# A change to a kernel

A Trainium2 kernel in raw Bass. Each change is traced through the code before it is run; then its result is given, and at the end why.

## The inputs

From the reference program:

~~~python
kernel_name = 'mk_seq_preln_d1_jaxref_r8_f4f777'
_drawn_inputs = setup_inputs
def setup_inputs(seed: int=0):
    np.random.seed(seed)
    _w = jnp.asarray
    def _L0_attn_setup():
        import jax, jax.numpy as jnp
        import numpy as np
        import math
        D = 128
        H = 16
        HEAD_D = D // H
        T = 256
        B = 4
        key = jax.random.key(seed)
        k1, k2, k3 = jax.random.split(key, 3)
        x = jax.random.normal(k1, (B, T, D), dtype=jnp.float32)
        w_attn = jax.random.normal(k2, (D, D + 2 * HEAD_D), dtype=jnp.float32) * (1.0 / math.sqrt(D))
        w_proj = jax.random.normal(k3, (D, D), dtype=jnp.float32) * (1.0 / math.sqrt(D))
        return {'x': x, 'w_attn': w_attn, 'w_proj': w_proj}
    _L0_attn_in = _L0_attn_setup()
    def _L0_ffn_setup():
        import jax, jax.numpy as jnp
        import numpy as np
        DIM = 128
        HEADS = 8
        NUM_EXPERTS = 8192
        NUM_KEYS = 32
        DIM_KEY = 64
        TOPK = 16
        def _rmsnorm(v, g):
            scale = jnp.sqrt(jnp.asarray(v.shape[-1], v.dtype))
            n = jnp.maximum(jnp.linalg.norm(v, axis=-1, keepdims=True), 1e-12)
            return v / n * g * scale
        key = jax.random.key(seed)
        ks = jax.random.split(key, 6)
        B, N = (2, 64)
        x = jax.random.normal(ks[0], (B, N, DIM), dtype=jnp.float32)
        gamma = jnp.ones((DIM,), dtype=jnp.float32)
        wq = jax.random.normal(ks[1], (2 * HEADS * DIM_KEY, DIM), dtype=jnp.float32) * 0.02
        keys = jax.random.normal(ks[2], (HEADS, NUM_KEYS, 2, DIM_KEY), dtype=jnp.float32) * 0.02
        table_down = jax.random.normal(ks[3], (NUM_EXPERTS, DIM), dtype=jnp.float32) * 0.02
        table_up = jax.random.normal(ks[4], (NUM_EXPERTS, DIM), dtype=jnp.float32) * 0.02
        return {'x': x, 'gamma': gamma, 'wq': wq, 'keys': keys, 'table_down': table_down, 'table_up': table_up}
    _L0_ffn_in = _L0_ffn_setup()
    _d = {'L0_attn_x': _L0_attn_in['x'], 'L0_attn_w_attn': _L0_attn_in['w_attn'], 'L0_attn_w_proj': _L0_attn_in['w_proj'], 'L0_ffn_gamma': _L0_ffn_in['gamma'], 'L0_ffn_wq': _L0_ffn_in['wq'], 'L0_ffn_keys': _L0_ffn_in['keys'], 'L0_ffn_table_down': _L0_ffn_in['table_down'], 'L0_ffn_table_up': _L0_ffn_in['table_up']}
    _x0 = _d['L0_attn_x']
    _d['L0_attn_x'] = jax.random.normal(jax.random.fold_in(jax.random.key(seed), 1), (16, 256, 128), dtype=_x0.dtype)
    del _x0
    return _d
def setup_inputs(seed=0):
    import zlib
    import numpy as np
    out = dict(_drawn_inputs(seed))
    spreads = {'L0_ffn_gamma': (1.0, 0.6)}
    factors = {'L0_ffn_wq': 8.0, 'L0_ffn_keys': 8.0, 'L0_ffn_table_down': 8.0, 'L0_ffn_table_up': 8.0}
    for name, (base, spread) in spreads.items():
        noise = np.random.default_rng([zlib.crc32(name.encode()), seed]).standard_normal(out[name].shape)
        drawn = base * np.exp(spread * noise) if base else spread * noise
        out[name] = jnp.asarray(drawn.astype(out[name].dtype))
    for name, factor in factors.items():
        out[name] = (out[name] * factor).astype(out[name].dtype)
    return out
~~~

## The kernel

This version passes the check below. Parts that the changes do not touch are left out, as marked.

~~~python
import concourse.bass as bass
from concourse import mybir
from contextlib import ExitStack
FP32 = mybir.dt.float32
BF16 = mybir.dt.bfloat16
FP16 = mybir.dt.float16
ALU = mybir.AluOpType
ACT = mybir.ActivationFunctionType
AX = mybir.AxisListType
P = 128
BATCHES, T, D = 16, 256, 128
TILES = T // P
H, HD = 16, 8
FH, KEYS, DK = 8, 32, 64
EXPERTS = KEYS * KEYS
CH = EXPERTS // P
TOPK = 16
LISTS = 2 * FH
LN_EPS = 1e-5
MASKED = -float(2 ** 100)
LOWEST = -3.0e38
SIM_PEAK = float(2 ** 15)
Q_PIECE = (0, 0, 0, 1, 1, 2)
K_PIECE = (0, 1, 2, 0, 1, 0)
STACK = len(Q_PIECE) * HD
PAIR_BLOCKS = ((0, 1, 16), (1, 1, 8), (2, 2, 5), (4, 4, 3), (8, 8, 1))
PAIRS = sum(na * nb for _, na, nb in PAIR_BLOCKS)
BANK = 512
MAX_STEPS = 12
def later(batch):
    return not isinstance(batch, int) or batch > 0
def held(eng, value):
    return value if isinstance(value, int) else eng.to_reg(value)
def build(nc, x, w_attn, w_proj, gamma, wq, keys, down, up, consts, out):
    ctx = ExitStack()
    with ctx:
        def sb(name, shape, dt=FP32):
            return ctx.enter_context(nc.sbuf_tensor(name, shape, dt))
        raised = {}
        def signal(name, per_batch=1):
            sem = ctx.enter_context(nc.semaphore(name))
            raised[sem] = per_batch
            return sem
        def at(sem, batch, n):
            return batch * raised[sem] + n
        def every(sem, batch):
            return at(sem, batch, raised[sem])
        y_scratch = nc.dram_tensor("y_scratch", (2 * HD, H, T), FP32, kind="Internal").ap()
        q_scratch = nc.dram_tensor("q_scratch", (P, 3, T), BF16, kind="Internal").ap()
        SEL = P + 4 * BANK + T
        ident = sb("ident", [P, P])
        cb = sb("cb", [P, SEL], BF16)
        ident_bf = cb[:, 0:P]
        mask_q0 = cb[:, P:P + BANK]
        mask_q1 = cb[:, P + BANK:P + 2 * BANK]
        mask_t0 = cb[:, P + 2 * BANK:P + 3 * BANK]
        mask_t1 = cb[:, P + 3 * BANK:P + 4 * BANK]
        ones_row = cb[0:1, P + 4 * BANK:SEL]
        ident_h = sb("ident_h", [P, P], FP16)
        sel = sb("sel", [P, EXPERTS], FP16)
        wa = sb("wa", [P, D + 2 * HD])
        wp = sb("wp", [P, D])
        gam = sb("gam", [P, 1])
        wkey = sb("wkey", [P, LISTS * KEYS])
        wdt = sb("wdt", [P, EXPERTS])
        wu = sb("wu", [P, CH, D])
        xin = sb("xin", [P, TILES, D])
# ... lines 68 to 77 left out
        q_stack = sb("q_stack", [STACK + 1, H, T], BF16)
        k_stack = sb("k_stack", [STACK + 1, T], BF16)
# ... lines 80 to 125 left out
        gated_t = sb("gated_t", [P, CH, T])
# ... lines 127 to 131 left out
        score = [ctx.enter_context(nc.psum_tensor(f"score{n}", [P, EXPERTS], FP32)) for n in range(2)]
        att = [ctx.enter_context(nc.psum_tensor(f"att{n}", [P, BANK], FP32)) for n in range(2)]
        misc = [ctx.enter_context(nc.psum_tensor(f"misc{n}", [P, BANK], FP32)) for n in range(2)]
# ... lines 135 to 163 left out
        att_scores = signal("att_scores", MAX_STEPS)
# ... lines 165 to 190 left out
        SELECT = 3 * LISTS + len(PAIR_BLOCKS) + 1 + 3 * FH + 1
# ... lines 192 to 197 left out
        cut_arg_made = signal("cut_arg_made", 2)
        cut_prob_made = signal("cut_prob_made", 2)
        scores_made = signal("scores_made", TILES * FH)
        prob_made = signal("prob_made", TILES * FH)
        prob_masked = signal("prob_masked", TILES * FH)
        acc_added = signal("acc_added", TILES * (FH - 1))
        x2_copied = signal("x2_copied")
        acc_tp = signal("acc_tp", 2)
        gated = signal("gated", 2)
        down_made = signal("down_made")
        fin_made = signal("fin_made")
        out_stored = signal("out_stored", 16)
        block = ctx.enter_context(nc.Block())
        def schedule(eng, prologue, iteration):
            prologue()
            iteration(0, d=False, f=True, a=True, p=True)
            with eng.Fori(1, BATCHES - 2) as i:
                iteration(i, d=True, f=True, a=True, p=True)
            iteration(BATCHES - 2, d=True, f=True, a=True, p=False)
            iteration(BATCHES - 1, d=True, f=True, a=False, p=False)
            iteration(BATCHES, d=True, f=False, a=False, p=False)
        @block.sync
        def _(eng):
# ... lines 221 to 234 left out
            def stack_pieces(b):
# ... lines 236 to 245 left out
                if later(b):
                    eng.wait_ge(att_scores, used)
                eng.wait_ge(scratch_in, stored)
                view = q_scratch.rearrange("(h d) s t -> s d h t", d=HD)
                for c in range(len(Q_PIECE)):
                    rows = slice(c * HD, (c + 1) * HD)
                    eng.dma_start(q_stack[rows, :, :], view[Q_PIECE[c]]).then_inc(stack_in, 16)
                    eng.dma_start(k_stack[rows, :],
                                  qk_piece[D - 2 * HD:D - HD, K_PIECE[c], T:2 * T]).then_inc(stack_in, 16)
            def place_max_row(b):
# ... lines 256 to 258 left out
                if later(b):
                    eng.wait_ge(att_scores, used)
                row = q_stack[STACK:STACK + 1, :, :].rearrange("o h (j t) -> o (h j) t", t=P)
                eng.dma_start(row, max_t[:, :]).then_inc(max_row_in, 16)
# ... lines 263 to 284 left out
            def prologue():
                load_x(0)
                eng.dma_start(consts_f, consts).then_inc(consts_in, 16)
                eng.dma_start(ident[:, :], consts[:, 0:P]).then_inc(consts_in, 16)
                for dst, src in ((wa[:, :], w_attn), (wp[:, :], w_proj), (gam[:, :], gamma),
                                 (wqs[:, :], wq.rearrange("k l d -> k (l d)")), (keyt[:, :], keys), (wdt[:, :], down),
                                 (wu[:, :, :], up.rearrange("(c p) d -> p c d", p=P))):
                    eng.dma_start(dst, src).then_inc(weights_in, 16)
                eng.wait_ge(setup_dve, 3)
                eng.dma_start(k_stack[STACK:STACK + 1, :], ones_row).then_inc(ones_in, 16)
                load_x(1)
                stack_pieces(0)
                load_residual(0)
                place_max_row(0)
                spread_weighed(0)
                stack_pieces(1)
            def iteration(i, d, f, a, p):
                if p:
                    load_x(i + 2)
                if a:
                    load_residual(i + 1)
                    place_max_row(i + 1)
                    spread_weighed(i + 1)
                if d:
                    store(i - 1)
                if p:
                    stack_pieces(i + 2)
# ... lines 312 to 314 left out
        def _(eng):
# ... lines 316 to 327 left out
            def scale(b):
                eng.wait_ge(ln2_step, every(ln2_step, b))
                if later(b):
                    eng.wait_ge(xn_made, at(xn_made, b, 0))
                eng.tensor_tensor(scale2[:, :], bounded[:, :], half_neg[:, :], ALU.pow).then_inc(scale2_made, 1)
            def sim_low_piece(b, j):
                eng.wait_ge(sim_high, at(sim_high, b, j + 1))
                if later(b):
                    eng.wait_ge(piece_tp, at(piece_tp, b, 0))
                v = sim[:, j, :].rearrange("p (h k) -> p h k", h=FH)
                eng.tensor_tensor(pieces[:, j, :, 1, :], v, pieces[:, j, :, 0, :],
                                  ALU.subtract).then_inc(sim_low, 1)
            def add_head(b, j, h):
                eng.wait_ge(prob_masked, at(prob_masked, b, j * FH + h + 1))
                if h == 1:
                    if later(b):
                        eng.wait_ge(acc_tp, at(acc_tp, b, 0))
                    so_far = prob[:, j * FH, :]
                else:
                    eng.wait_ge(acc_added, at(acc_added, b, j * (FH - 1) + h - 1))
                    so_far = acc[:, j, :]
                eng.tensor_tensor(acc[:, j, :], so_far, prob[:, j * FH + h, :], ALU.add).then_inc(acc_added, 1)
            def prologue():
                eng.memset(half_neg[:, :], -0.5).then_inc(setup_pool, 1)
                eng.memset(v_cols[:, :, :], 0.0).then_inc(setup_pool, 1)
                eng.memset(all_ones[:, :], 1.0).then_inc(setup_pool, 1)
                eng.wait_ge(setup_pool, 3)
                eng.memset(v_cols[:, :, HD:2 * HD], 1.0).then_inc(setup_pool, 1)
                rstd(0)
                rstd(1)
                qk_low_piece(0)
                eng.wait_ge(unit_step, 3)
                eng.tensor_tensor(unit_inv[:, :], unit[:, :], half_neg[:, 0:1], ALU.pow).then_inc(unit_step, 1)
                qk_low_piece(1)
                scale(0)
                sim_low_piece(0, 0)
                sim_low_piece(0, 1)
            def iteration(i, d, f, a, p):
                if p:
                    rstd(i + 2)
                if f:
                    for h in range(1, 5):
                        add_head(i, 0, h)
                if p:
                    qk_low_piece(i + 2)
                if f:
                    add_head(i, 0, 5)
                    add_head(i, 0, 6)
                if a:
                    scale(i + 1)
                if f:
                    add_head(i, 0, 7)
                    add_head(i, 1, 1)
                if a:
                    sim_low_piece(i + 1, 0)
                    sim_low_piece(i + 1, 1)
                if f:
                    for h in range(2, FH):
                        add_head(i, 1, h)
            schedule(eng, prologue, iteration)
        @block.scalar
        def _(eng):
            def xhat_back(b):
                eng.wait_ge(xhat_tp, every(xhat_tp, b))
                if later(b):
                    eng.wait_ge(v_made, at(v_made, b, 0))
                eng.activation(xhat_t[:, :], misc[0][:, 0:T], ACT.Copy).then_inc(xhat_t_made, 1)
            def qk_high_piece(b):
                eng.wait_ge(qk_made, every(qk_made, b))
                if later(b):
                    eng.wait_ge(stack_in, at(stack_in, b, 0))
                    eng.wait_ge(scratch_in, at(scratch_in, b, 0))
                eng.activation(qk_piece[:, 0, :], misc[1][:, :], ACT.Copy).then_inc(qk_high, 1)
            def qk_middle_piece(b):
                eng.wait_ge(qk_rest_made, every(qk_rest_made, b))
# ... lines 403 to 409 left out
            def copy_v(b):
                if later(b):
                    eng.wait_ge(av_made, at(av_made, b, 0))
                else:
                    eng.wait_ge(setup_pool, 4)
                eng.wait_ge(v_next_made, every(v_next_made, b))
                eng.activation(v_cols[:, :, 0:HD], v_next[:, :, :], ACT.Copy).then_inc(v_copied, 1)
            def max_scores_back(b, u):
                eng.wait_ge(max_scores, at(max_scores, b, u + 1))
                if u == 0 and later(b):
                    eng.wait_ge(max_step, at(max_step, b, 0))
                if u < 4:
                    dst = halves[0][:, 4 * u:4 * u + 4, 0, :]
                    src = att[u % 2][:, :].rearrange("p (h k) -> p h k", h=4)
                else:
                    dst = late_scores[:, 2 * (u - 4):2 * (u - 3), :].rearrange("p h k -> p (h k)")
                    src = att[u % 2][:, :]
                eng.activation(dst, src, ACT.Copy).then_inc(max_kept, 1)
            def max_back(b):
                eng.wait_ge(max_tp, every(max_tp, b))
                if later(b):
                    eng.wait_ge(max_row_in, at(max_row_in, b, 0))
                eng.activation(max_t[:, :], misc[0][0:H * TILES, 0:P], ACT.Copy).then_inc(max_t_made, 1)
            def att_exp(b, u):
                if u == 0 and later(b):
                    eng.wait_ge(av_made, at(av_made, b, 0))
                eng.wait_ge(att_scores, at(att_scores, b, u + 1))
                if u < 8:
                    dst = probs0[:, 2 * u:2 * u + 2, :].rearrange("p h t -> p (h t)")
# ... lines 439 to 452 left out
            def xn_back(b):
                eng.wait_ge(xn_tp, every(xn_tp, b))
                if later(b):
                    eng.wait_ge(hidden, at(hidden, b, 0))
                    eng.wait_ge(sim_made, at(sim_made, b, 0))
                eng.activation(xn_t[:, :], misc[0][:, 0:T], ACT.Copy).then_inc(xn_t_made, 1)
            def sim_back(b, j):
                eng.wait_ge(sim_made, at(sim_made, b, j + 1))
                if later(b):
                    eng.wait_ge(select_step, at(select_step, b, 0))
                    eng.wait_ge(sim_low, at(sim_low, b, 0))
                eng.activation(sim[:, j, :], misc[1 - j][:, :], ACT.Copy).then_inc(sim_kept, 1)
                eng.wait_ge(sim_kept, at(sim_kept, b, j + 1))
                if later(b):
                    eng.wait_ge(piece_tp, at(piece_tp, b, 0))
                v = sim[:, j, :].rearrange("p (h k) -> p h k", h=FH)
                eng.activation(pieces[:, j, :, 0, :], v, ACT.Copy).then_inc(sim_high, 1)
            def pieces_back(b, j):
                eng.wait_ge(piece_tp, at(piece_tp, b, j + 1))
                if later(b):
                    eng.wait_ge(scores_made, at(scores_made, b, 0))
                eng.activation(pieces_t[:, j, :, :].rearrange("p h t -> p (h t)"),
                               misc[j][:, :].bitcast(FP16), ACT.Copy).then_inc(piece_t_made, 1)
            def activate(b, n):
                eng.wait_ge(hidden, at(hidden, b, n + 1))
                if later(b):
                    eng.wait_ge(gated, at(gated, b, 0))
                eng.activation(act_t[:, 4 * n:4 * n + 4, :].rearrange("p c t -> p (c t)"),
                               score[n][:, :], ACT.Gelu).then_inc(act_made, 1)
            def best_exp(b, j):
                eng.wait_ge(shifted_made, at(shifted_made, b, j + 1))
                if not later(b):
                    eng.wait_ge(unit_step, 6)
                eng.activation(exps[:, j, :, :].rearrange("p h k -> p (h k)"),
                               shifted[:, j, :, :].rearrange("p h k -> p (h k)"), ACT.Exp,
                               scale=unit[:, :]).then_inc(exps_made, 1)
            def log_sum(b, j):
                eng.wait_ge(total_made, at(total_made, b, j + 1))
                eng.activation(log_total[:, j, :], total[:, j, :], ACT.Ln).then_inc(log_made, 1)
# ... lines 492 to 494 left out
            def pair_probs(b, j, h):
                g = j * FH + h
                eng.wait_ge(scores_made, at(scores_made, b, g + 1))
                if later(b):
                    eng.wait_ge(acc_added, at(acc_added, b - 1, j * (FH - 1) + max(h, 1)))
                elif g == 0:
                    eng.wait_ge(setup_dve, 3)
                    eng.wait_ge(norms_made, 1)
                eng.activation(prob[:, g, :], score[g % 2][:, :], ACT.Exp, bias=neg_lse[:, j, h:h + 1],
                               scale=unit[:, :]).then_inc(prob_made, 1)
# ... lines 505 to 514 left out
                for u in range(MAX_STEPS):
                    att_exp(0, u)
                weighed_back(0)
                qk_high_piece(1)
                v_back(1)
                qk_middle_piece(1)
                xn_back(0)
                sim_back(0, 0)
                sim_back(0, 1)
            def iteration(i, d, f, a, p):
                if a:
                    copy_v(i + 1)
                    for u in range(6):
                        max_scores_back(i + 1, u)
                if f:
                    pieces_back(i, 0)
                    pieces_back(i, 1)
                if a:
                    for u in range(6, MAX_STEPS):
                        max_scores_back(i + 1, u)
                if f:
                    best_exp(i, 0)
                    log_sum(i, 0)
                if a:
                    max_back(i + 1)
                if f:
                    threshold(i, 0)
                    pair_probs(i, 0, 0)
                    pair_probs(i, 0, 1)
                if a:
                    att_exp(i + 1, 0)
                    att_exp(i + 1, 1)
                if f:
# ... lines 548 to 585 left out
                    for h in range(3):
                        pair_probs(i, 1, h)
                if a:
                    xn_back(i + 1)
                if f:
                    pair_probs(i, 1, 3)
                    pair_probs(i, 1, 4)
                if a:
                    sim_back(i + 1, 0)
                    sim_back(i + 1, 1)
                if f:
                    for h in range(5, FH):
                        pair_probs(i, 1, h)
            schedule(eng, prologue, iteration)
        @block.vector
        def _(eng):
            def ln1(b):
                eng.wait_ge(x_in, every(x_in, b))
                for j in range(TILES):
                    eng.bn_stats(stat1[:, j, :], xin[:, j, :]).then_inc(ln1_step, 1)
                value = held(eng, at(ln1_step, b, TILES))
                if later(b):
                    eng.wait_ge(setup_dve, 1)
                eng.wait_ge(ln1_step, value)
                for j in range(TILES):
                    eng.bn_aggr(mv1[:, j, :], stat1[:, j, :]).then_inc(ln1_step, 1)
                eng.wait_ge(ln1_step, at(ln1_step, b, 2 * TILES))
                if later(b):
                    eng.wait_ge(rstd1_made, at(rstd1_made, b, 0))
                eng.tensor_scalar(ln_tmp[:, :], mv1[:, :, 1], LN_EPS, None, ALU.add).then_inc(ln1_step, 1)
            def make_xhat(b):
                eng.wait_ge(rstd1_made, every(rstd1_made, b))
                eng.wait_ge(ln1_step, every(ln1_step, b))
                if later(b):
                    eng.wait_ge(xhat_tp, at(xhat_tp, b, 0))
                for j in range(TILES):
                    eng.tensor_scalar(xhat[:, j, :], xin[:, j, :], mv1[:, j, 0:1], rstd1[:, j:j + 1],
                                      ALU.subtract, ALU.mult).then_inc(xhat_made, 1)
            def qk_remainder(b):
                eng.wait_ge(qk_high, every(qk_high, b))
                eng.wait_ge(qk_made, every(qk_made, b))
                if later(b):
                    eng.wait_ge(qk_low, at(qk_low, b, 0))
                eng.tensor_tensor(qk_rest[:, :], misc[1][:, :], qk_piece[:, 0, :],
                                  ALU.subtract).then_inc(qk_rest_made, 1)
            def fold_max(b, first, last):
# ... lines 632 to 646 left out
                eng.tensor_reduce(neg_max[:, :, :], halves[4][:, :, :, :], AX.X, ALU.max,
                                  negate=True).then_inc(max_step, 1)
            def make_y(b):
                if later(b):
                    eng.wait_ge(proj_made, at(proj_made, b, 0))
                eng.wait_ge(y_loaded, every(y_loaded, b))
                eng.reciprocal(y_t[:, :], y_in[:, 1, :]).then_inc(y_inverse, 1)
                eng.wait_ge(y_inverse, every(y_inverse, b))
                eng.tensor_tensor(y_t[:, :], y_in[:, 0, :], y_t[:, :], ALU.mult).then_inc(y_t_made, 1)
# ... lines 656 to 680 left out
            def make_xn(b):
                eng.wait_ge(scale2_made, every(scale2_made, b))
                eng.wait_ge(ln2_step, every(ln2_step, b))
                if later(b):
                    eng.wait_ge(xn_tp, at(xn_tp, b, 0))
                for j in range(TILES):
                    eng.tensor_scalar(xn[:, j, :], x2[:, j, :], mv2[:, j, 0:1], scale2[:, j:j + 1],
                                      ALU.subtract, ALU.mult).then_inc(xn_made, 1)
            def select(b, j):
                n = j * SELECT
                keys_of = [sim[:, j, l * KEYS:(l + 1) * KEYS] for l in range(LISTS)]
# ... lines 692 to 750 left out
            def sum_best(b, j):
                eng.wait_ge(exps_made, at(exps_made, b, j + 1))
                eng.tensor_reduce(total[:, j, :], exps[:, j, :, :], AX.X, ALU.add).then_inc(total_made, 1)
            def log_sum_exp(b, j):
                if later(b):
                    eng.wait_ge(prob_made, at(prob_made, b, 0))
                eng.wait_ge(log_made, at(log_made, b, j + 1))
                eng.scalar_tensor_tensor(neg_lse[:, j, :], best[:, j, :, 0], neg_unit[:, :],
                                         log_total[:, j, :], ALU.mult, ALU.subtract).then_inc(lse_step, 1)
                eng.wait_ge(select_step, at(select_step, b, (j + 1) * SELECT))
                eng.wait_ge(lse_step, at(lse_step, b, j + 1))
                eng.scalar_tensor_tensor(cut_arg[:, j, :], cut[:, j, :], unit[:, :],
                                         neg_lse[:, j, :], ALU.mult, ALU.add).then_inc(cut_arg_made, 1)
            def mask(b, j, h):
                g = j * FH + h
                if h == 0:
                    eng.wait_ge(cut_prob_made, at(cut_prob_made, b, j + 1))
                eng.wait_ge(prob_made, at(prob_made, b, g + 1))
                eng.scalar_tensor_tensor(prob[:, g, :], prob[:, g, :], cut_prob[:, j, h:h + 1], prob[:, g, :],
                                         ALU.is_ge, ALU.mult).then_inc(prob_masked, 1)
            def gate(b, j):
                eng.wait_ge(act_made, every(act_made, b))
                if later(b):
                    eng.wait_ge(down_made, at(down_made, b, 0))
                eng.wait_ge(acc_tp, at(acc_tp, b, j + 1))
                toks = slice(j * P, (j + 1) * P)
                eng.tensor_tensor(gated_t[:, :, toks], score[j][:, :].rearrange("p (c t) -> p c t", t=P),
                                  act_t[:, :, toks], ALU.mult).then_inc(gated, 1)
            def finish(b):
                eng.wait_ge(down_made, every(down_made, b))
                eng.wait_ge(x2_copied, every(x2_copied, b))
                if later(b):
                    eng.wait_ge(out_stored, at(out_stored, b, 0))
                eng.tensor_tensor(fin[:, :, :].rearrange("p j d -> p (j d)"),
                                  x2_kept[:, :, :].rearrange("p j d -> p (j d)"),
                                  misc[1][:, 0:TILES * D], ALU.add).then_inc(fin_made, 1)
            def prologue():
                ln1(0)
                make_xhat(0)
                eng.wait_ge(consts_in, 32)
                eng.tensor_copy(cb[:, :], consts_f[:, 0:SEL]).then_inc(setup_dve, 1)
                eng.tensor_copy(ident_h[:, :], consts_f[:, 0:P]).then_inc(setup_dve, 1)
                eng.tensor_copy(sel[:, :], consts_f[:, SEL:SEL + EXPERTS]).then_inc(setup_dve, 1)
                ln1(1)
                eng.wait_ge(wkey_made, 1)
                eng.tensor_scalar(wkey[:, :], misc[1][:, :], gam[:, 0:1], None, ALU.mult).then_inc(wkey_read, 1)
                qk_remainder(0)
                make_xhat(1)
# ... lines 799 to 802 left out
                eng.wait_ge(norms_made, 1)
                eng.tensor_reduce(unit[:, :], score[0][:, 0:BANK], AX.X, ALU.max).then_inc(unit_step, 1)
                eng.wait_ge(unit_step, 2)
                eng.tensor_scalar(unit[:, :], unit[:, :], 1e-30, D / SIM_PEAK ** 2, ALU.max,
# ... lines 807 to 817 left out
            def iteration(i, d, f, a, p):
                if f:
                    select(i, 0)
                if a:
                    fold_max(i + 1, 0, 1)
                if f:
                    sum_best(i, 0)
                if d:
                    gate(i - 1, 0)
                if a:
                    fold_max(i + 1, 1, 6)
                if d:
                    gate(i - 1, 1)
                if f:
                    log_sum_exp(i, 0)
                if p:
                    ln1(i + 2)
                    make_xhat(i + 2)
                if d:
                    finish(i - 1)
                if f:
                    select(i, 1)
                    mask(i, 0, 0)
                    mask(i, 0, 1)
                    mask(i, 0, 2)
                if p:
                    qk_remainder(i + 2)
                if f:
                    sum_best(i, 1)
                    mask(i, 0, 3)
                    mask(i, 0, 4)
                    mask(i, 0, 5)
                    mask(i, 0, 6)
                if a:
                    make_y(i + 1)
                if f:
                    mask(i, 0, 7)
                if a:
                    make_x2(i + 1)
                if f:
                    log_sum_exp(i, 1)
                    mask(i, 1, 0)
                if a:
                    make_xn(i + 1)
                if f:
                    for h in range(1, FH):
                        mask(i, 1, h)
            schedule(eng, prologue, iteration)
        @block.tensor
        def _(eng):
            def fold_keys():
                eng.wait_ge(weights_in, 7 * 16)
                for l in range(LISTS):
                    ins = eng.matmul(misc[1][:, l * KEYS:(l + 1) * KEYS], wqs[:, l * D:(l + 1) * D],
                                     keyt[:, l * KEYS:(l + 1) * KEYS], start=True, stop=True)
                ins.then_inc(wkey_made, 1)
            def two_transposes(bank, src, sig):
                for j in range(TILES):
                    ins = eng.transpose(bank[:, j * P:(j + 1) * P], src[:, j, :], ident[:, :])
                ins.then_inc(sig, 1)
            def xhat_transpose(b, reader, of_batch):
                eng.wait_ge(xhat_made, every(xhat_made, b))
                eng.wait_ge(reader, every(reader, of_batch))
                two_transposes(misc[0], xhat, xhat_tp)
            def project_qkv(b, reader, of_batch):
                eng.wait_ge(xhat_t_made, every(xhat_t_made, b))
                eng.wait_ge(reader, every(reader, of_batch))
                eng.matmul(misc[1][:, 0:T], wa[:, 0:D], xhat_t[:, :], start=True, stop=True)
                eng.matmul(misc[1][:, T:2 * T], wa[:, 2 * HD:D + 2 * HD], xhat_t[:, :],
                           start=True, stop=True).then_inc(qk_made, 1)
                for j in range(TILES):
                    ins = eng.matmul(misc[0][:, j * HD:(j + 1) * HD], xhat_t[:, j * P:(j + 1) * P],
                                     wa[:, D + HD:D + 2 * HD], start=True, stop=True)
                ins.then_inc(v_made, 1)
            def scores_for_max(b, u):
                if u == 0:
                    if later(b):
                        eng.wait_ge(av_kept, at(av_kept, b, 0))
                    eng.wait_ge(stack_in, every(stack_in, b))
                elif u == 1:
                    if later(b):
                        eng.wait_ge(x2_made, at(x2_made, b, 0))
                else:
                    eng.wait_ge(max_kept, at(max_kept, b, u - 1))
                bank = att[u % 2]
                nh, nk, h0, j = (4, P, 4 * u, 0) if u < 4 else (2, T, 2 * (u - 4), 1)
                eng.matmul(bank[:, :], ident_bf, mask_q0 if j == 0 else mask_q1, start=True, stop=False)
                for n in range(nh):
                    ins = eng.matmul(bank[:, n * nk:(n + 1) * nk], q_stack[0:STACK, h0 + n, j * P:(j + 1) * P],
                                     k_stack[0:STACK, 0:nk], start=False, stop=n == nh - 1)
                ins.then_inc(max_scores, 1)
            def max_transpose(b):
                eng.wait_ge(max_step, every(max_step, b))
                if later(b):
                    eng.wait_ge(piece_t_made, at(piece_t_made, b - 1, 1))
                else:
                    eng.wait_ge(xhat_t_made, at(xhat_t_made, b + 1, 1))
                eng.transpose(misc[0][0:H * TILES, 0:P], neg_max[:, :, :].rearrange("p h j -> p (h j)"),
                              ident[:, :]).then_inc(max_tp, 1)
            def scores_for_probs(b, u):
                if u == 0:
                    eng.wait_ge(max_row_in, every(max_row_in, b))
                    if not later(b):
                        eng.wait_ge(ones_in, 16)
                if u < 2:
                    eng.wait_ge(max_kept, every(max_kept, b))
                else:
                    eng.wait_ge(att_probs, at(att_probs, b, u - 1))
                bank = att[u % 2]
                if u < 8:
                    m, k, q = mask_t0, k_stack[:, 0:P], q_stack[:, 2 * u:2 * u + 2, :]
                else:
                    m, k, q = mask_t1, k_stack[:, P:T], q_stack[:, 4 * (u - 8):4 * (u - 7), P:T]
                eng.matmul(bank[:, :], ident_bf, m, start=True, stop=False)
                eng.matmul(bank[:, :], k, q, start=False, stop=True).then_inc(att_scores, 1)
            def weigh_values(b):
                eng.wait_ge(v_copied, every(v_copied, b))
                eng.wait_ge(att_probs, every(att_probs, b))
                for n in range(2):
                    for g in range(4):
                        h = 4 * g + 2 * n
                        eng.matmul(att[n][32 * g:32 * g + 32, :], v_cols[:, 0, :], probs0[:, h:h + 2, :],
                                   start=True, stop=False)
                    for g in range(4):
                        h = 4 * g + 2 * n
                        late = att[n][32 * g:32 * g + 32, :].rearrange("p (h t) -> p h t", t=T)[:, :, P:T]
                        ins = eng.matmul(late, v_cols[:, 1, :], probs1[:, h:h + 2, :], start=False, stop=True)
                ins.then_inc(av_made, 1)
            def project_y(b):
                eng.wait_ge(y_t_made, every(y_t_made, b))
                for j in range(TILES):
                    ins = eng.matmul(att[1][:, j * D:(j + 1) * D], y_t[:, j * P:(j + 1) * P], wp[:, :],
                                     start=True, stop=True)
                ins.then_inc(proj_made, 1)
            def xn_transpose(b, reader, of_batch):
                eng.wait_ge(xn_made, every(xn_made, b))
                eng.wait_ge(reader, every(reader, of_batch))
                two_transposes(misc[0], xn, xn_tp)
            def key_scores(b, reader, of_batch):
                eng.wait_ge(reader, every(reader, of_batch))
                eng.wait_ge(xn_t_made, every(xn_t_made, b))
                for j in range(TILES):
                    eng.matmul(misc[1 - j][:, :], xn_t[:, j * P:(j + 1) * P], wkey[:, :],
                               start=True, stop=True).then_inc(sim_made, 1)
            def hidden_chunks(b, n):
                eng.wait_ge(prob_made, at(prob_made, b, FH - 1 + n))
                for c in range(4 * n, 4 * n + 4):
                    ins = eng.matmul(score[n][:, (c % 4) * T:(c % 4 + 1) * T], wdt[:, c * P:(c + 1) * P],
                                     xn_t[:, :], start=True, stop=True)
                ins.then_inc(hidden, 1)
            def piece_transposes(b, j):
                eng.wait_ge(sim_kept, every(sim_kept, b))
                eng.wait_ge(sim_low, at(sim_low, b, j + 1))
                dst = misc[j][:, :].bitcast(FP16)
                for h in range(FH):
                    ins = eng.transpose(dst[:, h * P:(h + 1) * P],
                                        pieces[:, j, h, :, :].rearrange("p s k -> p (s k)"), ident_h[:, :])
                ins.then_inc(piece_tp, 1)
            def pair_scores(b, j, h):
                g = j * FH + h
                if h == 0:
                    eng.wait_ge(piece_t_made, at(piece_t_made, b, j + 1))
                if g < 2:
                    if later(b):
                        eng.wait_ge(gated, at(gated, b - 1, g + 1))
                elif FH <= g < FH + 2:
                    eng.wait_ge(act_made, at(act_made, b, g - FH + 1))
                else:
                    eng.wait_ge(prob_made, at(prob_made, b, g - 1))
                for half in range(2):
                    cols = slice(half * BANK, (half + 1) * BANK)
                    ins = eng.matmul(score[g % 2][:, cols], pieces_t[:, j, h, :], sel[:, cols],
                                     start=True, stop=True)
                ins.then_inc(scores_made, 1)
            def acc_transposes(b, j):
                eng.wait_ge(prob_made, at(prob_made, b, TILES * FH - 1 + j))
                eng.wait_ge(acc_added, at(acc_added, b, (FH - 1) * (j + 1)))
                for c in range(CH):
                    ins = eng.transpose(score[j][:, c * P:(c + 1) * P], acc[:, j, c * P:(c + 1) * P], ident[:, :])
                ins.then_inc(acc_tp, 1)
            def expert_output(b, of_batch):
                eng.wait_ge(piece_t_made, every(piece_t_made, of_batch))
                eng.wait_ge(gated, every(gated, b))
                for j in range(TILES):
                    for c in range(CH):
                        ins = eng.matmul(misc[1][:, j * D:(j + 1) * D], gated_t[:, c, j * P:(j + 1) * P],
                                         wu[:, c, :], start=c == 0, stop=c == CH - 1)
                ins.then_inc(down_made, 1)
            def prologue():
                eng.wait_ge(consts_in, 32)
                xhat_transpose(0, setup_pool, 0)
                fold_keys()
                project_qkv(0, wkey_read, 0)
                eng.wait_ge(unit_step, 1)
                eng.matmul(score[0][:, 0:BANK], all_ones[:, :], wkey_sq[:, :], start=True,
                           stop=True).then_inc(norms_made, 1)
                xhat_transpose(1, v_next_made, 0)
                eng.wait_ge(setup_dve, 3)
# ... lines 1016 to 1021 left out
                project_qkv(1, qk_rest_made, 0)
                project_y(0)
                eng.wait_ge(setup_done, 2)
                xn_transpose(0, v_next_made, 1)
                key_scores(0, qk_rest_made, 1)
            def iteration(i, d, f, a, p):
                if a:
                    for u in range(6):
                        scores_for_max(i + 1, u)
                if f:
                    piece_transposes(i, 0)
                    piece_transposes(i, 1)
                if a:
                    for u in range(6, MAX_STEPS):
                        scores_for_max(i + 1, u)
                if d:
                    acc_transposes(i - 1, 0)
                    acc_transposes(i - 1, 1)
                if a:
                    max_transpose(i + 1)
                if f:
                    pair_scores(i, 0, 0)
                    pair_scores(i, 0, 1)
                if a:
                    scores_for_probs(i + 1, 0)
                    scores_for_probs(i + 1, 1)
                if d:
                    expert_output(i - 1, i if f else i - 1)
                if f:
                    pair_scores(i, 0, 2)
                if a:
                    scores_for_probs(i + 1, 2)
                    scores_for_probs(i + 1, 3)
                if p:
                    xhat_transpose(i + 2, max_t_made, i + 1)
                if f:
                    pair_scores(i, 0, 3)
                if a:
                    scores_for_probs(i + 1, 4)
                    scores_for_probs(i + 1, 5)
                if f:
                    pair_scores(i, 0, 4)
                if a:
                    scores_for_probs(i + 1, 6)
                    scores_for_probs(i + 1, 7)
                if p:
                    project_qkv(i + 2, fin_made if d else piece_t_made, i - 1 if d else i)
# ... lines 1069 to 1072 left out
                        scores_for_probs(i + 1, u)
                if f:
                    pair_scores(i, 0, 6)
                if a:
                    weigh_values(i + 1)
                if f:
                    pair_scores(i, 0, 7)
                    hidden_chunks(i, 0)
                    hidden_chunks(i, 1)
                if a:
                    project_y(i + 1)
                if f:
                    for h in range(3):
                        pair_scores(i, 1, h)
                if a:
                    xn_transpose(i + 1, v_next_made if p else max_t_made, i + 2 if p else i + 1)
                if f:
                    pair_scores(i, 1, 3)
                    pair_scores(i, 1, 4)
                if a:
                    key_scores(i + 1, qk_rest_made if p else fin_made, i + 2 if p else i - 1)
                if f:
                    for h in range(5, FH):
                        pair_scores(i, 1, h)
            schedule(eng, prologue, iteration)
def constants():
    import numpy as np
    eye = np.eye(P, dtype=np.float32)
    q, k = np.arange(P)[:, None], np.arange(P)[None, :]
    tri = np.where(k > q, np.float32(MASKED), np.float32(0))
    none = np.zeros((P, P), np.float32)
    masks = [np.tile(tri, (1, 4)), np.tile(np.hstack([none, tri]), (1, 2)),
             np.tile(np.hstack([tri.T, none]), (1, 2)), np.tile(tri.T, (1, 4))]
    pair = np.arange(EXPERTS)
    spread = np.concatenate([(np.arange(KEYS)[:, None] == pair // KEYS),
                             (np.arange(KEYS)[:, None] == pair % KEYS)]).astype(np.float32)
    return np.hstack([eye] + masks + [np.ones((P, T), np.float32), np.vstack([spread, spread])])
def kernel(L0_attn_x, L0_attn_w_attn, L0_attn_w_proj, L0_ffn_gamma, L0_ffn_wq, L0_ffn_keys,
           L0_ffn_table_down, L0_ffn_table_up):
    import numpy as np
    import concourse.bacc as bacc
    from concourse.bass_utils import run_bass_kernel_spmd
# ... lines 1115 to 1127 left out
    args = [nc.dram_tensor(n, a.shape, mybir.dt.from_np(a.dtype), kind="ExternalInput").ap()
            for n, a in arrays.items()]
    out = nc.dram_tensor("out", (BATCHES, T, D), FP32, kind="ExternalOutput").ap()
# ... lines 1131 to 1134 left out
~~~

## The check

Each version is built for the chip and then run in the instruction-level simulator with its race detector on. The run must end, and the outputs must be finite and agree with the reference within bounds. A version can fail by a data race, a semaphore race, a deadlock, NaN or inf, wrong values, a read of memory that it has not written, or a refusal by the build. The simulator fills memory that was never written with NaN and refuses most reads of bytes that still belong to an earlier tile.

## Change 1, to the kernel above

~~~diff
--- before.py
+++ after.py
@@ -47,15 +47,13 @@
             return at(sem, batch, raised[sem])
         y_scratch = nc.dram_tensor("y_scratch", (2 * HD, H, T), FP32, kind="Internal").ap()
         q_scratch = nc.dram_tensor("q_scratch", (P, 3, T), BF16, kind="Internal").ap()
-        SEL = P + 4 * BANK + T
+        SEL = P + 2 * BANK + T
         ident = sb("ident", [P, P])
         cb = sb("cb", [P, SEL], BF16)
         ident_bf = cb[:, 0:P]
-        mask_q0 = cb[:, P:P + BANK]
-        mask_q1 = cb[:, P + BANK:P + 2 * BANK]
-        mask_t0 = cb[:, P + 2 * BANK:P + 3 * BANK]
-        mask_t1 = cb[:, P + 3 * BANK:P + 4 * BANK]
-        ones_row = cb[0:1, P + 4 * BANK:SEL]
+        mask_q = cb[:, P:P + BANK].rearrange("p (n k) -> p n k", k=P)
+        mask_t = cb[:, P + BANK:P + 2 * BANK].rearrange("p (n k) -> p n k", k=P)
+        ones_row = cb[0:1, P + 2 * BANK:SEL]
         ident_h = sb("ident_h", [P, P], FP16)
         sel = sb("sel", [P, EXPERTS], FP16)
         wa = sb("wa", [P, D + 2 * HD])
@@ -204,7 +202,7 @@
         x2_copied = signal("x2_copied")
         acc_tp = signal("acc_tp", 2)
         gated = signal("gated", 2)
-        down_made = signal("down_made")
+        down_made = signal("down_made", 2)
         fin_made = signal("fin_made")
         out_stored = signal("out_stored", 16)
         block = ctx.enter_context(nc.Block())
@@ -377,13 +375,14 @@
                     scale(i + 1)
                 if f:
                     add_head(i, 0, 7)
-                    add_head(i, 1, 1)
+                    for h in range(1, 6):
+                        add_head(i, 1, h)
                 if a:
                     sim_low_piece(i + 1, 0)
                     sim_low_piece(i + 1, 1)
                 if f:
-                    for h in range(2, FH):
-                        add_head(i, 1, h)
+                    add_head(i, 1, 6)
+                    add_head(i, 1, 7)
             schedule(eng, prologue, iteration)
         @block.scalar
         def _(eng):
@@ -462,6 +461,7 @@
                     eng.wait_ge(select_step, at(select_step, b, 0))
                     eng.wait_ge(sim_low, at(sim_low, b, 0))
                 eng.activation(sim[:, j, :], misc[1 - j][:, :], ACT.Copy).then_inc(sim_kept, 1)
+            def sim_high_piece(b, j):
                 eng.wait_ge(sim_kept, at(sim_kept, b, j + 1))
                 if later(b):
                     eng.wait_ge(piece_tp, at(piece_tp, b, 0))
@@ -521,20 +521,20 @@
                 xn_back(0)
                 sim_back(0, 0)
                 sim_back(0, 1)
+                sim_high_piece(0, 0)
+                sim_high_piece(0, 1)
             def iteration(i, d, f, a, p):
                 if a:
                     copy_v(i + 1)
                     for u in range(6):
                         max_scores_back(i + 1, u)
-                if f:
+                    for u in range(6, MAX_STEPS):
+                        max_scores_back(i + 1, u)
+                if f:
+                    best_exp(i, 0)
+                    log_sum(i, 0)
                     pieces_back(i, 0)
                     pieces_back(i, 1)
-                if a:
-                    for u in range(6, MAX_STEPS):
-                        max_scores_back(i + 1, u)
-                if f:
-                    best_exp(i, 0)
-                    log_sum(i, 0)
                 if a:
                     max_back(i + 1)
                 if f:
@@ -592,10 +592,13 @@
                     pair_probs(i, 1, 4)
                 if a:
                     sim_back(i + 1, 0)
-                    sim_back(i + 1, 1)
                 if f:
                     for h in range(5, FH):
                         pair_probs(i, 1, h)
+                if a:
+                    sim_back(i + 1, 1)
+                    sim_high_piece(i + 1, 0)
+                    sim_high_piece(i + 1, 1)
             schedule(eng, prologue, iteration)
         @block.vector
         def _(eng):
@@ -824,6 +827,8 @@
                     sum_best(i, 0)
                 if d:
                     gate(i - 1, 0)
+                if p:
+                    ln1(i + 2)
                 if a:
                     fold_max(i + 1, 1, 6)
                 if d:
@@ -831,23 +836,23 @@
                 if f:
                     log_sum_exp(i, 0)
                 if p:
-                    ln1(i + 2)
                     make_xhat(i + 2)
+                if f:
+                    mask(i, 0, 0)
+                    mask(i, 0, 1)
+                    select(i, 1)
                 if d:
                     finish(i - 1)
-                if f:
-                    select(i, 1)
-                    mask(i, 0, 0)
-                    mask(i, 0, 1)
-                    mask(i, 0, 2)
                 if p:
                     qk_remainder(i + 2)
                 if f:
+                    mask(i, 0, 2)
                     sum_best(i, 1)
                     mask(i, 0, 3)
                     mask(i, 0, 4)
                     mask(i, 0, 5)
                     mask(i, 0, 6)
+                    log_sum_exp(i, 1)
                 if a:
                     make_y(i + 1)
                 if f:
@@ -855,7 +860,6 @@
                 if a:
                     make_x2(i + 1)
                 if f:
-                    log_sum_exp(i, 1)
                     mask(i, 1, 0)
                 if a:
                     make_xn(i + 1)
@@ -901,10 +905,11 @@
                     eng.wait_ge(max_kept, at(max_kept, b, u - 1))
                 bank = att[u % 2]
                 nh, nk, h0, j = (4, P, 4 * u, 0) if u < 4 else (2, T, 2 * (u - 4), 1)
-                eng.matmul(bank[:, :], ident_bf, mask_q0 if j == 0 else mask_q1, start=True, stop=False)
                 for n in range(nh):
-                    ins = eng.matmul(bank[:, n * nk:(n + 1) * nk], q_stack[0:STACK, h0 + n, j * P:(j + 1) * P],
-                                     k_stack[0:STACK, 0:nk], start=False, stop=n == nh - 1)
+                    eng.matmul(bank[:, n * nk:(n + 1) * nk], q_stack[0:STACK, h0 + n, j * P:(j + 1) * P],
+                               k_stack[0:STACK, 0:nk], start=n == 0, stop=False)
+                late = bank[:, :].rearrange("p (n k) -> p n k", k=nk)[:, :, nk - P:nk]
+                ins = eng.matmul(late, ident_bf, mask_q[:, 0:nh, :], start=False, stop=True)
                 ins.then_inc(max_scores, 1)
             def max_transpose(b):
                 eng.wait_ge(max_step, every(max_step, b))
@@ -925,11 +930,12 @@
                     eng.wait_ge(att_probs, at(att_probs, b, u - 1))
                 bank = att[u % 2]
                 if u < 8:
-                    m, k, q = mask_t0, k_stack[:, 0:P], q_stack[:, 2 * u:2 * u + 2, :]
+                    nq, k, q = T, k_stack[:, 0:P], q_stack[:, 2 * u:2 * u + 2, :]
                 else:
-                    m, k, q = mask_t1, k_stack[:, P:T], q_stack[:, 4 * (u - 8):4 * (u - 7), P:T]
-                eng.matmul(bank[:, :], ident_bf, m, start=True, stop=False)
-                eng.matmul(bank[:, :], k, q, start=False, stop=True).then_inc(att_scores, 1)
+                    nq, k, q = P, k_stack[:, P:T], q_stack[:, 4 * (u - 8):4 * (u - 7), P:T]
+                eng.matmul(bank[:, :], k, q, start=True, stop=False)
+                early = bank[:, :].rearrange("p (n t) -> p n t", t=nq)[:, :, 0:P]
+                eng.matmul(early, ident_bf, mask_t[:, 0:BANK // nq, :], start=False, stop=True).then_inc(att_scores, 1)
             def weigh_values(b):
                 eng.wait_ge(v_copied, every(v_copied, b))
                 eng.wait_ge(att_probs, every(att_probs, b))
@@ -995,13 +1001,12 @@
                 for c in range(CH):
                     ins = eng.transpose(score[j][:, c * P:(c + 1) * P], acc[:, j, c * P:(c + 1) * P], ident[:, :])
                 ins.then_inc(acc_tp, 1)
-            def expert_output(b, of_batch):
+            def expert_output(b, j, of_batch):
                 eng.wait_ge(piece_t_made, every(piece_t_made, of_batch))
-                eng.wait_ge(gated, every(gated, b))
-                for j in range(TILES):
-                    for c in range(CH):
-                        ins = eng.matmul(misc[1][:, j * D:(j + 1) * D], gated_t[:, c, j * P:(j + 1) * P],
-                                         wu[:, c, :], start=c == 0, stop=c == CH - 1)
+                eng.wait_ge(gated, at(gated, b, j + 1))
+                for c in range(CH):
+                    ins = eng.matmul(misc[1][:, j * D:(j + 1) * D], gated_t[:, c, j * P:(j + 1) * P],
+                                     wu[:, c, :], start=c == 0, stop=c == CH - 1)
                 ins.then_inc(down_made, 1)
             def prologue():
                 eng.wait_ge(consts_in, 32)
@@ -1028,14 +1033,14 @@
                 if a:
                     for u in range(6):
                         scores_for_max(i + 1, u)
-                if f:
-                    piece_transposes(i, 0)
-                    piece_transposes(i, 1)
-                if a:
                     for u in range(6, MAX_STEPS):
                         scores_for_max(i + 1, u)
                 if d:
                     acc_transposes(i - 1, 0)
+                if f:
+                    piece_transposes(i, 0)
+                    piece_transposes(i, 1)
+                if d:
                     acc_transposes(i - 1, 1)
                 if a:
                     max_transpose(i + 1)
@@ -1045,10 +1050,10 @@
                 if a:
                     scores_for_probs(i + 1, 0)
                     scores_for_probs(i + 1, 1)
+                if f:
+                    pair_scores(i, 0, 2)
                 if d:
-                    expert_output(i - 1, i if f else i - 1)
-                if f:
-                    pair_scores(i, 0, 2)
+                    expert_output(i - 1, 0, i if f else i - 1)
                 if a:
                     scores_for_probs(i + 1, 2)
                     scores_for_probs(i + 1, 3)
@@ -1056,6 +1061,8 @@
                     xhat_transpose(i + 2, max_t_made, i + 1)
                 if f:
                     pair_scores(i, 0, 3)
+                if d:
+                    expert_output(i - 1, 1, i if f else i - 1)
                 if a:
                     scores_for_probs(i + 1, 4)
                     scores_for_probs(i + 1, 5)
@@ -1079,11 +1086,12 @@
                     pair_scores(i, 0, 7)
                     hidden_chunks(i, 0)
                     hidden_chunks(i, 1)
+                    pair_scores(i, 1, 0)
+                    pair_scores(i, 1, 1)
                 if a:
                     project_y(i + 1)
                 if f:
-                    for h in range(3):
-                        pair_scores(i, 1, h)
+                    pair_scores(i, 1, 2)
                 if a:
                     xn_transpose(i + 1, v_next_made if p else max_t_made, i + 2 if p else i + 1)
                 if f:
@@ -1100,9 +1108,7 @@
     eye = np.eye(P, dtype=np.float32)
     q, k = np.arange(P)[:, None], np.arange(P)[None, :]
     tri = np.where(k > q, np.float32(MASKED), np.float32(0))
-    none = np.zeros((P, P), np.float32)
-    masks = [np.tile(tri, (1, 4)), np.tile(np.hstack([none, tri]), (1, 2)),
-             np.tile(np.hstack([tri.T, none]), (1, 2)), np.tile(tri.T, (1, 4))]
+    masks = [np.tile(tri, (1, 4)), np.tile(tri.T, (1, 4))]
     pair = np.arange(EXPERTS)
     spread = np.concatenate([(np.arange(KEYS)[:, None] == pair // KEYS),
                              (np.arange(KEYS)[:, None] == pair % KEYS)]).astype(np.float32)
~~~

### Trace

1. The diff, hunk by hunk:
 - `SEL` goes from 128+2048+256 = 2432 to 128+1024+256 = 1408. `cb` shrinks, with two masks of 512 columns viewed as `(n k)`, k=128.
 - `down_made` goes to 2 per batch.
 - Pool: `add_head(i,1,2..5)` moves before `sim_low_piece(i+1,*)`.
 - Scalar: `sim_back` splits off `sim_high_piece` (`sim`, `pieces`). All twelve `max_scores_back` come first, and `pieces_back` follows `best_exp`/`log_sum`. `sim_back(i+1,1)` and the high pieces go last.
 - Vector: `ln1`, `mask(i,0,0..2)`, `finish`, and `log_sum_exp(i,1)` move.
 - Tensor: masks are added after the scores in `att[0/1]`. `expert_output` splits by `j` on `misc[1]`. The transposes and `pair_scores(i,1,0..1)` move.
 - `constants()` drops two masks.

2. Constant layout. The array is 128 + 512 + 512 + 256 + 1024 = 2432 columns. The kernel reads `consts_f[:, 0:1408]` and `consts_f[:, SEL:SEL + EXPERTS]` = 1408:2432, which ends exactly. `ones_row` is 1152:1408, 256 ones. The declaration of `consts_f` is not printed; its uses match the new array. `cb` is written by `tensor_copy(cb[:, :], ...)`, and tensor waits `setup_dve, 3` in its prologue before any attention score. The new names therefore have a writer.

3. Does `scores_for_max` without an opening full-bank matmul accumulate onto old data? For u=0: nh=4, nk=128. The n=0 matmul has `start=True` over columns 0:128, K=48, M=128. The Trainium skill's PSUM page says `first_mm` clears the bits of the whole 2 KiB bank on the written quadrants, here all four. The n=1..3 matmuls find clear bits and overwrite 128:512. The mask then finds bits set and adds. `late` is `[:, 4, 0:128]`, 512 columns against `mask_q[:, 0:4, :]`. For u=4 and u=11: nh=2, nk=256, `late` is columns 128:256 and 384:512, 256 elements against `mask_q[:, 0:2, :]`. The old second mask was `[none, tri]` per head, the same places. Closed on counts and bits.

4. The early columns for u>=4 never see `stop=True`. The PSUM page gives `last_mm` no effect on hardware, and `weigh_values` already sets `stop=True` only on matmuls over the P:T columns in the same way. Reads are ordered by `max_scores`, incremented on the last matmul of a queue whose matmuls complete in order. A legal end.

5. `scores_for_probs`. u=0..7: nq=256, `early` takes query columns 0:128 of each of two heads, mask `[128, 2, 128]`; the old mask was `[tri.T, none]`. u=8..11: nq=128, `early` is the whole bank and `BANK // nq` is 4. The score matmul starts the bank with all 512 columns, so the mask adds. Does adding -2^100 last change values? It absorbs any ordinary score either way, giving about -2^100 before and after; unmasked columns now add 0 or nothing. The values hold.

6. `down_made`. `expert_output(b,0)` brings it to 2b+1 and `(b,1)` to 2b+2. `finish` waits `every` = 2b+2; `gate(b,0)` waits `at(b,0)` = 2b, all of the earlier batch. For b=0 that gives 2, for b=7 16, for b=15 32. `gated` waited as 2b+j+1 matches `gate(b,j)`, which writes only its own token half of `gated_t`.

7. Can `misc[1]` be disturbed between the two halves? Between them stand `scores_for_probs(i+1,2..3)` on `att`, `xhat_transpose` on `misc[0]`, and `pair_scores(i,0,3)` on `score[1]`. The second half's `start=True` clears bits of the finished first half but not its data. `project_qkv(i+2)` waits `fin_made` of i-1. At i=14, `key_scores` waits `fin_made` of 13. At i=16, `of_batch` is 15. The bank stays owned until `finish`.

8. Score banks. `acc_transposes(i-1,0)` waits `prob_made` 15 of that batch, so g=14 has left `score[0]`; j=1 waits 16. `gate` reads after `acc_tp`, and `pair_scores` g=0,1 wait `gated` 1,2. `pair_scores(i,1,0)` and `(1,1)` wait `act_made` 1,2, so the earlier position before `project_y` overwrites nothing unread.

9. `piece_transposes(i,*)` now stands between the acc transposes. It waits `sim_kept, every`, so both `misc` banks are read, and `sim_low` j+1, which follows `sim_high`. `max_transpose(i+1)` waits `piece_t_made` at (i,1), which frees `misc[0]`; `expert_output` waits both for `misc[1]`.

10. Split `sim_back`. `sim_back(i+1,1)` after `pair_probs(i,1,7)`: does tensor need it sooner? Pair scores 5..7 wait only on `prob_made`, and `misc[0]` is next written under `sim_kept`. `sim_high_piece` waits `sim_kept` j+1 and `piece_tp` of earlier batches. The prologue calls both pairs, so batch 0 increments `sim_high` twice.

11. Pool cycle check. `add_head(i,1,5)` needs `mask(i,1,5)`, hence `pair_probs(i,1,5)`, which stands before the high pieces. Neither waits on `sim_low_piece(i+1,*)`. Heads 6 and 7 follow it, and scalar's high pieces wait on no head of batch i. No cycle. `acc` and `prob` counts keep their order.

12. Scalar and vector at the top. Twelve `max_scores_back` need only tensor's twelve scores, in the same order. `best_exp(i,0)` needs `select(i,0)`, first on vector; `log_sum` needs `sum_best(i,0)`, after `fold_max(i+1,0,1)`, fed by copies scalar has issued. `gate(i-1,0)` needs `acc_transposes(i-1,0)`, ahead of anything needing `pieces_back`. `fold_max(i+1,1,6)` then lets `max_transpose` go; `gate(i-1,1)` needs `acc_transposes(i-1,1)`, itself before it.

13. `ln1(i+2)` early: waits `x_in`, and its step counts keep their order. `rstd(i+2)` is first on pool. The waits of `load_x` are not printed; its place on sync is ahead of this iteration's other loads.

14. Masks 0 and 1 before `select(i,1)` need `threshold(i,0)` and `pair_probs(i,0,0..1)`. Those need `max_back` and `log_sum_exp(i,0)`, all earlier. `finish(i-1)` needs both expert halves; the second sits behind `pair_scores(i,0,3)`, needing `prob_made` 2, and att scores 2..3. No vector step after `finish` feeds those. `mask(i,0,2)` after `qk_remainder(i+2)` delays `add_head(i,0,2)`, but the remainder waits only on older `qk_low`.

15. `log_sum_exp(i,1)` before `make_y(i+1)` needs `log_sum(i,1)` on scalar, in unprinted lines. `pair_probs(i,1,0)` takes `neg_lse[:, 1]` as bias, so the log sum should precede it there. Whether an unprinted scalar step before it waits on `make_y` or `make_x2` cannot be read. With j=1 slices, the `neg_lse` and `cut_arg` writes touch nothing of j=0.

16. Weighing. No fault follows from the printed lines. The riskiest access is the n=1..3 score matmul with `start=False`, closed by `start=n == 0` clearing the whole bank. The remaining doubt is the unprinted scalar order around `log_sum(i,1)` and any shared buffers. The forecast is a pass.

Verdict before the run: it passes the check (chance of passing: 84 in 100).

### Result

The version passed the check.

## Why change 1 passed

A near version deadlocked:

~~~text
DeadlockException: Deadlock detected!
simulate(): machine quiescent with 21 timeline(s) still parked — deadlock:
  Core 0: DVE waits for ACT, ACT waits for PE, PE waits for DVE.
  The program has branches, so an instruction said to be still to come may never run.
  Core 0: DVE is stuck at I-2116 (EventSemaphore, just before kernel.py:632): qk_high (Sem116) is 3 and must be >= 4. ACT I-984 (Activation, kernel.py:399) would add 1, but comes 2 instructions after I-979, where ACT is stuck.
[cut]
~~~

From that version to this one:

~~~diff
--- before.py
+++ after.py
@@ -842,8 +842,8 @@
                     mask(i, 0, 1)
                     select(i, 1)
+                if d:
+                    finish(i - 1)
                 if p:
                     qk_remainder(i + 2)
-                if d:
-                    finish(i - 1)
                 if f:
                     mask(i, 0, 2)
~~~

`qk_remainder(i + 2)` waits `eng.wait_ge(qk_high, every(qk_high, b))`. That copy needs `qk_made`, which `project_qkv(i + 2)` raises. Where `d` and `p` hold, its reader is `fin_made` of batch i-1, because both use `misc[1]`. `finish(i - 1)` on the vector queue must therefore precede `qk_remainder(i + 2)`, and here it does. `finish` itself waits for both halves of `expert_output(i - 1)`. The second half stands before `project_qkv(i + 2)` on the tensor queue. The printed steps ahead of it need `make_xhat(i + 2)` and older work, none of it behind `finish`.

The near version swapped the two vector calls. Its message fits i=1, the first iteration with `d` true. Batch 3 needs `qk_high` 4, and batches 0, 1 and 2 had given 3. Iteration 0 got through since its `project_qkv(2)` waited for `piece_t_made`. DVE stood before the remainder, ACT two instructions before its `qk_high` copy, likely at the `qk_made` wait, and PE likely at `fin_made`, which the unreached `finish(0)` would raise.

The rule comes from the code, and the message confirms the cycle: a wait must not need an increment placed behind it on its own in-order queue.

On a chip. No chip run of this version is shown, and a pass in the simulator leaves that open.

The trace in hindsight. The forecast was right. Steps 7 and 14 hold the decisive facts: `project_qkv(i + 2)` waits for `finish(i-1)`, and nothing `finish` needs comes after it on the vector queue. They were never joined.

Step 14 is false at "the remainder waits only on older `qk_low`": it also waits for `qk_high` and `qk_made` of batch i+2, the very link to `fin_made`. Step 12 is false at "need only tensor's twelve scores": u=0 of a later batch also waits for `max_step` of earlier batches, harmlessly.

Steps 13 and 15 rested on left-out lines. The result settles, for the simulator, the doubt over scalar order around `log_sum(i,1)`.

To carry over. When calls are reordered on one queue of a raw semaphore kernel, follow each wait through the other engines back to its source, and check that no increment it needs stands later on the same queue, above all where a bank's next writer waits for this queue's reader.
